# A change to a kernel

A Trainium2 kernel in Tile for eight cores. Each change is traced through the code before it is run; then its result is given, and at the end why.

## The inputs

From the reference program:

~~~python
kernel_name = 'mk_xattn_ffn_d1_seqx_r8_cacaa6'
~~~

The reference program's inputs, by name, type and shape, before any split over the cores:

~~~text
x: bfloat16 [128, 64, 128]
ctx_1024: bfloat16 [128, 64, 128]
L0_xattn_w: bfloat16 [1, 1, 128]
L0_xattn_u: bfloat16 [1, 1, 128]
L0_ffn_Ws1: bfloat16 [128, 512]
L0_ffn_bs1: bfloat16 [512]
L0_ffn_Ws2: bfloat16 [256, 128]
L0_ffn_bs2: bfloat16 [128]
L0_ffn_We1: bfloat16 [12, 128, 768]
L0_ffn_be1: bfloat16 [12, 768]
L0_ffn_We2: bfloat16 [12, 384, 128]
L0_ffn_be2: bfloat16 [12, 128]
L0_ffn_Wr: bfloat16 [128, 12]
L0_ffn_br: bfloat16 [12]
~~~

## The kernel

This version passes the check below.

~~~python
import concourse.tile as tile
from concourse import mybir, bass
from concourse.libnrt import PhysicalAddress, logical_to_physical_core_id
from concourse.replica_groups import get_dma_mask_from_physical
dt = mybir.dt
AF = mybir.ActivationFunctionType
OP = mybir.AluOpType
AX = mybir.AxisListType
F32, BF, FH = dt.float32, dt.bfloat16, dt.float16
E, CAP, TAU, OVF = 12, 256, 1.5, 13
def input_shard_spec():
    s = ("core_a", "core_b", "hbm")
    return {"x": (s, None, None), "ctx_1024": (s, None, None)}
def kernel(tc, ins, outs):
    nc = tc.nc
    V, A, T, G = nc.vector, nc.scalar, nc.tensor, nc.gpsimd
    out = outs[0]
    with (
        tc.tile_pool(name="sb", bufs=1) as sb,
        tc.tile_pool(name="wk", bufs=2) as wk,
        tc.tile_pool(name="pacc", bufs=1, space=bass.MemoryType.PSUM) as pacc,
        tc.tile_pool(name="ps", bufs=6, space=bass.MemoryType.PSUM) as ps,
    ):
        def bank(shape, dtype=F32):
            return ps.tile(shape, dtype, name="bk", tag="bk")
        c_sb = [sb.tile([128, 4, 128], BF, name="c_sb%d" % h) for h in range(2)]
        x_sb = [sb.tile([128, 4, 128], BF, name="x_sb%d" % h) for h in range(2)]
        tokv = lambda t: t.rearrange("b t d -> (b t) d").rearrange("(h p k) d -> h p k d", h=2, k=4)
        wu = sb.tile([128, 2], BF, name="wu")
        nc.scalar.dma_start(wu[:, 0:1], ins["L0_xattn_w"].rearrange("a b c -> c (a b)"))
        nc.scalar.dma_start(c_sb[1][:], tokv(ins["ctx_1024"])[1])
        A.preload_act_table_set("natural_log_exp_and_others")
        nc.sync.dma_start(c_sb[0][:], tokv(ins["ctx_1024"])[0])
        nc.sync.dma_start(x_sb[0][:], tokv(ins["x"])[0])
        nc.sync.dma_start(wu[:, 1:2], ins["L0_xattn_u"].rearrange("a b c -> c (a b)"))
        nc.sync.dma_start(x_sb[1][:], tokv(ins["x"])[1])
        wr = sb.tile([128, E], BF, name="wr")
        nc.sync.dma_start(wr[:], ins["L0_ffn_Wr"][:])
        ws1 = sb.tile([128, 512], BF, name="ws1")
        nc.sync.dma_start(ws1[:], ins["L0_ffn_Ws1"][:])
        ws2 = sb.tile([128, 2, 128], BF, name="ws2")
        nc.sync.dma_start(ws2[:], ins["L0_ffn_Ws2"].rearrange("(p c) d -> p c d", c=2))
        bs1 = sb.tile([128, 2, 2], BF, name="bs1")
        nc.sync.dma_start(bs1[:], ins["L0_ffn_bs1"].rearrange("(a p c) -> p a c", a=2, c=2))
        be1 = sb.tile([E, 768], BF, name="be1")
        nc.sync.dma_start(be1[:], ins["L0_ffn_be1"][:])
        brow = sb.tile([128, 14, 128], BF, name="brow")
        w1 = sb.tile([128, E, 768], BF, name="w1")
        w2 = sb.tile([128, E, 3, 128], BF, name="w2")
        for q in range(4):
            s = slice(3 * q, 3 * q + 3)
            nc.sync.dma_start(w1[:, s, :], ins["L0_ffn_We1"][s].rearrange("e d h -> d e h"))
            nc.sync.dma_start(w2[:, s], ins["L0_ffn_We2"][s].rearrange("e (p c) d -> p e c d", c=3))
        ones = sb.tile([128, 128], BF, name="ones")
        ident = sb.tile([128, 128], BF, name="ident")
        V.memset(ones[:], 1.0)
        G.affine_select(ident[:], ones[:], [[1, 128]], OP.is_equal, 0.0, base=0, channel_multiplier=-1)
        W = sb.tile([128, 9, 128], BF, name="W")
        G.tensor_copy(W[:, 3, :], ident[:])
        G.tensor_copy(W[:, 5, :], ident[:])
        V.memset(brow[:].rearrange("p a b -> p (a b)").bitcast(F32), 0.0)
        onf = sb.tile([128, 256], F32, name="onf")
        V.memset(onf[:], 1.0)
        eps = sb.tile([128, 1], F32, name="eps")
        V.memset(eps[:], 1e-5)
        neg = sb.tile([128, 1], F32, name="neg")
        V.memset(neg[:], -1.0)
        idx = sb.tile([128, 208], dt.uint16, name="idx")
        V.memset(idx[:, 192:208], 0)
        nc.sync.dma_start(brow[0:1, 0:12, :], ins["L0_ffn_be2"][:].unsqueeze(0))
        nc.sync.dma_start(brow[0:1, 13, 0:E], ins["L0_ffn_br"][:].unsqueeze(0))
        nc.sync.dma_start(brow[0:1, 12, :], ins["L0_ffn_bs2"][:].unsqueeze(0))
        c128 = sb.tile([128, 1], F32, name="c128")
        V.memset(c128[:], 128.0)
        U = sb.tile([128, 128], BF, name="U")
        G.affine_select(U[:], ones[:], [[1, 128]], OP.is_gt, 0.0, base=0, channel_multiplier=-1)
        io12 = sb.tile([128, E], F32, name="io12")
        G.iota(io12[:], [[1, E]], base=0, channel_multiplier=0, allow_small_or_imprecise_dtypes=True)
        vals = [sb.tile([128, 2, 8], FH, name="vals%d" % h) for h in range(2)]
        for h in range(2):
            G.iota(vals[h][:, 0, :], [[128, 4], [0, 2]], base=1 + 512 * h, channel_multiplier=1, allow_small_or_imprecise_dtypes=True)
        PE, ACT, DVE = mybir.EngineType.PE, mybir.EngineType.Activation, mybir.EngineType.DVE
        io256 = sb.tile([128, 256, 8], FH, name="io256")
        R = sb.tile([128, 8, 8, 16], FH, name="R")
        iof = sb.tile([128, 640], FH, name="iof")
        flg = sb.tile([128, 2, 4, 2], BF, name="flg")
        late = sb.tile([1, 1], dt.int32, name="late")
        bsc = sb.tile([128, 2, 2], F32, name="bsc")
        def moreconst():
            G.iota(io256[:], [[1, 256], [0, 8]], base=0, channel_multiplier=0, allow_small_or_imprecise_dtypes=True)
            G.tensor_copy(R[:], ident[:].rearrange("p (m q) -> p m q", m=8).unsqueeze(2).to_broadcast([128, 8, 8, 16]))
            G.iota(iof[:], [[1, 640]], base=0, channel_multiplier=0, allow_small_or_imprecise_dtypes=True)
            G.tensor_copy(bsc[:], bs1[:])
        with tc.manual_schedule(engines={PE, ACT, DVE}):
            warm = bank([128, 512])
            ewp = sb.tile([128, 5], F32, name="ewp")
            dk = sb.tile([128, 256], F32, name="dk")
            acc = [pacc.tile([128, 4, 128], F32, name="acc%d" % h) for h in range(2)]
            S = [sb.tile([128, 4, 2, 128], BF, name="S%d" % h) for h in range(2)]
            FF = [sb.tile([128, 258], BF, name="FF%d" % h) for h in range(2)]
            GG = [sb.tile([128, 258], BF, name="GG%d" % h) for h in range(2)]
            xT = [sb.tile([128, 4, 128], BF, name="xT%d" % h) for h in range(2)]
            xTa = sb.tile([128, 8, 128], BF, name="xTa")
            t = {}
            def tl(name, h, shape, dtype=F32):
                t[name, h] = sb.tile(shape, dtype, name="%s_%d" % (name, h))
                return t[name, h]
            def turn(h):
                t["cT", h] = bank([128, 4, 128], BF)
                for b in range(4):
                    T.transpose(t["cT", h][:, b, :], c_sb[h][:, b, :], ident[:])
            def addx(h):
                T.matmul(acc[h][:], ident[:], x_sb[h][:], start=True, stop=False, skip_group_check=True)
            def ek(h):
                A.activation(S[h][:, :, 0, :], t["cT", h][:], AF.Exp)
            def pv(h):
                V.tensor_tensor(S[h][:, :, 1, :], t["cT", h][:], S[h][:, :, 0, :], OP.mult)
            def zs(h):
                z = t["z", h] = bank([128, 2, 256])
                for d in range(2):
                    for b in range(4):
                        T.matmul(z[:, d, :], W[:, b if d == 0 else 3 - b, :], S[h][:, b, :, :], start=(b == 0), stop=(b == 3))
            def scan(h):
                z = t["z", h]
                V.tensor_tensor_scan(FF[h][:, 1:257], dk[:], z[:, 0, :], 0.0, OP.mult, OP.add)
                V.tensor_tensor_scan(GG[h][:, 255::-1], dk[:], z[:, 1, ::-1], 0.0, OP.mult, OP.add)
                V.memset(FF[h][:, 0:256:16], 0.0)
                V.memset(GG[h][:, 16:258:16], 0.0)
            def stat(h, tag, src, bs):
                if ("st" + tag, h) not in t:
                    tl("st" + tag, h, [128, 4, 6])
                    tl("mv" + tag, h, [128, 4, 2])
                for b in bs:
                    V.bn_stats(t["st" + tag, h][:, b, :], src(b))
            def aggr(h, tag):
                for b in range(4):
                    V.bn_aggr(t["mv" + tag, h][:, b, :], t["st" + tag, h][:, b, :])
            def stats1(h, bs=range(4)):
                stat(h, "1", lambda b: x_sb[h][:, b, :], bs)
            def stats2(h, bs=range(4)):
                stat(h, "2", lambda b: t["xb", h][b // 2][:, b % 2, :], bs)
            def rstd(h, tag):
                rs = tl("rs" + tag, h, [128, 4])
                A.activation(rs[:], t["mv" + tag, h][:, :, 1], AF.Ln, bias=eps[:])
                A.activation(rs[:], rs[:], AF.Exp, scale=-0.5)
            def er(h):
                rs, mv = t["rs1", h], t["mv1", h]
                rn, mr = tl("rn", h, [128, 4]), tl("mr", h, [128, 4])
                tl("er", h, [128, 4, 128])
                G.tensor_scalar(rn[:], rs[:], -1.0, None, OP.mult)
                G.tensor_tensor(mr[:], mv[:, :, 0], rs[:], OP.mult)
            def er2(h, bs=range(4)):
                for b in bs:
                    A.activation(t["er", h][:, b, :], x_sb[h][:, b, :], AF.Exp, bias=t["mr", h][:, b:b + 1], scale=t["rn", h][:, b:b + 1])
            def loc(h, s):
                o = t["o%d" % s, h] = bank([128, 4, 128])
                for m in range(4):
                    T.matmul(o[:], S[h][:, m, s, :], W[:, 4 - m:8 - m, :], start=(m == 0), stop=False)
            def car(h, s):
                o = t["o%d" % s, h]
                T.matmul(o[:], FF[h][:, 128 * s:128 * s + 128], W[:, 5:9, :], start=False, stop=False)
                T.matmul(o[:], GG[h][:, 1 + 128 * s:129 + 128 * s], W[:, 0:4, :], start=False, stop=True)
            def den(h, bs=slice(0, 4)):
                if ("d2", h) not in t:
                    tl("d2", h, [128, 4, 128])
                    tl("res", h, [128, 4, 128], BF)
                V.scalar_tensor_tensor(t["d2", h][:, bs], t["er", h][:, bs], 1.0, t["o0", h][:, bs], OP.add, OP.mult)
            def inv(h, bs=slice(0, 4)):
                d2 = t["d2", h]
                A.activation(d2[:, bs], d2[:, bs], AF.Ln)
                A.activation(d2[:, bs], d2[:, bs], AF.Exp, scale=-1.0)
            def res(h, bs=slice(0, 4)):
                V.tensor_tensor(t["res", h][:, bs], t["o1", h][:, bs], t["d2", h][:, bs], OP.mult)
            hi, lo = slice(2, 4), slice(0, 2)
            def addx2(h):
                xb = t["xb", h] = [bank([128, 2, 128]), bank([128, 2, 128])]
                for i, bs in ((1, hi), (0, lo)):
                    T.matmul(xb[i][:], ident[:], x_sb[h][:, bs, :], start=True, stop=False)
            def add(h, bs):
                T.matmul(t["xb", h][bs.start // 2][:], ident[:], t["res", h][:, bs, :], start=False, stop=True)
            def addr(h):
                T.matmul(acc[h][:], ident[:], t["res", h][:], start=False, stop=False, skip_group_check=True)
            def shift(h):
                V.scalar_tensor_tensor(tl("nm", h, [128, 4])[:], t["mv2", h][:, :, 0], -1.0, t["rs2", h][:], OP.mult, OP.mult)
            def apply(h, eng):
                rs, xb, nm = t["rs2", h], t["xb", h], t["nm", h]
                if ("xf", h) not in t:
                    tl("xf", h, [128, 4, 128], BF)
                    t["xp", h] = bank([128, 4, 128], BF)
                for b in (2, 3) if eng is A else (0, 1):
                    xf, rb, nb = t["xf", h][:, b, :], rs[:, b:b + 1], nm[:, b:b + 1]
                    if eng is A:
                        A.activation(xf, xb[1][:, b % 2, :], AF.Identity, bias=nb, scale=rb)
                    else:
                        V.tensor_scalar(xf, xb[0][:, b, :], rb, nb, OP.mult, OP.add)
            def turn2(h):
                for b in (2, 0, 3, 1):
                    T.transpose(t["xp", h][:, b, :], t["xf", h][:, b, :], ident[:])
            def evac(h):
                V.tensor_copy(xT[h][:], t["xp", h][:])
                G.tensor_copy(xTa[:, 4 * h:4 * h + 4, :], xT[h][:])
            def logit(h):
                lp = t["lp", h]
                for b in range(4):
                    T.matmul(lp[:, b, :], xT[h][:, b, :], wr[:], start=False, stop=(b == 3))
            def prelogit(h):
                lp = t["lp", h] = bank([128, 4, E])
                T.matmul(lp[:], ones[:], brow[:, 13:14, 0:E].to_broadcast([128, 4, E]), start=True, stop=False)
            def top(h, bs=range(4)):
                if 0 in bs:
                    tl("m8", h, [128, 4, 8])
                for b in bs:
                    V.max(t["m8", h][:, b, :], t["lp", h][:, b, :])
            def where(h):
                mi = tl("mi", h, [128, 4, 8], dt.uint32)
                for b in range(4):
                    V.max_index(mi[:, b, :], t["m8", h][:, b, :], t["lp", h][:, b, :])
            def onehot(h):
                oh = tl("oh", h, [128, 4, 2, E], BF)
                V.tensor_tensor(oh[:], io12[:].unsqueeze(1).unsqueeze(1).to_broadcast([128, 4, 2, E]), t["mi", h][:, :, 0:2].unsqueeze(3).to_broadcast([128, 4, 2, E]), OP.is_equal)
            def mark(h):
                oh = t["oh", h]
                V.tensor_tensor(tl("mk", h, [128, 4, E], BF)[:], oh[:, :, 0], oh[:, :, 1], OP.add)
            def weights(h):
                m8 = t["m8", h]
                ed = tl("ed", h, [128, 4])
                G.tensor_tensor(ed[:], m8[:, :, 0], m8[:, :, 1], OP.subtract)
                A.activation(ed[:], ed[:], AF.Tanh, scale=0.5 / TAU)
                G.tensor_scalar(vals[h][:, 1, 0::2], ed[:], 0.5, 0.5, OP.mult, OP.add)
                G.tensor_scalar(vals[h][:, 1, 1::2], ed[:], -0.5, 0.5, OP.mult, OP.add)
            def precum():
                cum = t["cum", 1] = bank([128, 5, E])
                for b in range(4):
                    T.matmul(cum[:], ones[:], t["mk", 0][:, b:b + 1, :].to_broadcast([128, 5, E]), start=(b == 0), stop=False)
            def cumul(h):
                mk = t["mk", h]
                if h == 0:
                    t["cum", 0] = bank([128, 5, E])
                cum = t["cum", h]
                T.matmul(cum[:, 0:4, :], U[:], mk[:], start=(h == 0), stop=False)
                for k in (2, 1, 0):
                    n = 4 if h and k == 0 else 3 - k
                    T.matmul(cum[:, k + 1:k + 1 + n, :], ones[:], mk[:, k:k + 1, :].to_broadcast([128, n, E]), start=False, stop=(k == 0))
            def fill():
                sh = tl("sh", 1, [128, E], BF)
                A.activation(sh[:], t["cum", 1][:, 4, :], AF.Relu, bias=c128[:], scale=-1.0)
                T.matmul(t["cum", 1][:, 1:4, :], ident[:], sh[:].unsqueeze(1).to_broadcast([128, 3, E]), start=False, stop=True, skip_group_check=True)
            def payload(h):
                Bm = tl("Bm", h, [128, 2, 8, E], FH)
                G.tensor_tensor(Bm[:], t["oh", h][:].rearrange("p b k e -> p (b k) e").unsqueeze(1).to_broadcast([128, 2, 8, E]), vals[h][:].unsqueeze(3).to_broadcast([128, 2, 8, E]), OP.mult)
            def place(h, step):
                if step == 0:
                    tmp = tl("tmp", h, [128, 4, 2, E])
                    V.tensor_tensor(tmp[:], t["cum", h][:, 0:4, :].unsqueeze(2).to_broadcast([128, 4, 2, E]), t["oh", h][:], OP.mult)
                    return
                qv = tl("qv", h, [128, 4, 2], FH)
                with nc.allow_low_precision("slot positions are integers below 2048"):
                    V.reduce_sum(qv[:], t["tmp", h][:], AX.X)
            def flag(h):
                if h == 0:
                    G.tensor_scalar(flg[:, 0, 0:3], t["qv", 0][:, 0:3], 128.0, None, OP.is_ge)
                    G.tensor_scalar(flg[:, 0, 3:4], t["qv", 0][:, 3:4], 256.0, None, OP.is_ge)
                else:
                    G.tensor_scalar(flg[:, 1], t["qv", 1][:], 256.0, None, OP.is_ge)
            def spread(h, part):
                lo = t["qv", h][:].rearrange("p b k -> p (b k)").unsqueeze(1)
                if part < 2:
                    if part == 0:
                        tl("am", h, [128, 128, 8], FH)
                    s = slice(4 * part, 4 * part + 4)
                    V.tensor_tensor(t["am", h][:, :, s], io256[:, 128 * h:128 * h + 128, 0:4], lo[:, :, s].to_broadcast([128, 128, 4]), OP.is_equal)
                else:
                    am2, o, j = tl("am2", h, [128, 128, 2], FH), 128 - 128 * h, 6 - 6 * h
                    V.tensor_tensor(am2[:], io256[:, o:o + 128, 0:2], lo[:, :, j:j + 2].to_broadcast([128, 128, 2]), OP.is_equal)
            def slots(h, part):
                if part < 2:
                    for j in range(4 * part, 4 * part + 4):
                        T.matmul(tp[:, h, :, :], t["am", h][:, :, j], t["Bm", h][:, :, j, :], start=(h + j == 0), stop=False, skip_group_check=True)
                else:
                    for j in range(2):
                        T.matmul(tp[:, 1 - h, :, :], t["am2", h][:, :, j], t["Bm", h][:, :, 6 - 6 * h + j, :], start=False, stop=(h == 1 and j == 1), skip_group_check=True)
            acts = [[sb.tile([128, 512], BF, name="acts%d%d" % (h, c)) for c in range(2)] for h in range(2)]
            def supg(h, c):
                t["pg", h, c] = bank([128, 512])
                T.matmul(t["pg", h, c][:], ws1[:, 256 + c:512:2], xT[h][:], start=True, stop=True)
            def supa(h, c):
                t["pa", h, c] = bank([128, 512])
                T.matmul(t["pa", h, c][:], ws1[:, c:256:2], xT[h][:], start=True, stop=True)
            def sup(h, c):
                supg(h, c)
                supa(h, c)
            def sact(h, c):
                gl = t["gls", h, c] = sb.tile([128, 512], BF, name="gls%d%d" % (h, c))
                A.activation(gl[:], t["pg", h, c][:], AF.Gelu, bias=bsc[:, 1, c:c + 1])
            def smul(h, c):
                V.scalar_tensor_tensor(acts[h][c][:], t["pa", h, c][:], bsc[:, 0, c:c + 1], t["gls", h, c][:], OP.add, OP.mult)
            def sdown(h):
                T.matmul(acc[h][:], ones[:], brow[:, 12:13, :].to_broadcast([128, 4, 128]), start=False, stop=False, skip_group_check=True)
                for b in range(4):
                    for c in range(2):
                        T.matmul(acc[h][:, b, :], acts[h][c][:, 128 * b:128 * b + 128], ws2[:, c, :], start=False, stop=False, skip_group_check=True)
            bcol = sb.tile([128, 72], F32, name="bcol")
            def bias(cols):
                for i in range(6):
                    o = (i // 3) * 384 + i % 3
                    T.matmul(cols[:, 12 * i:12 * i + 12], be1[:, o:o + 382:3], ident[0:E, 0:E], start=True, stop=True)
            def warmup(to, n):
                for _ in range(n):
                    T.matmul(to, ones[:], ones[:], start=True, stop=True)
            def ews(j, c, k):
                A.activation(ewp[:, j:j + 1], wu[:, c:c + 1], AF.Exp, scale=k)
            def diag(blk, j):
                V.tensor_scalar(W[:, blk, :], ident[:], ewp[:, j:j + 1], None, OP.mult)
            warmup(warm[:, 0:128], 18)
            turn(0)
            for j in range(4):
                ews(j, 0, float(j + 1))
            ek(0)
            for blk, j in ((2, 0), (1, 1), (0, 2)):
                diag(blk, j)
            turn(1)
            stats1(0, (0,))
            pv(0)
            ek(1)
            ews(4, 1, 1.0)
            A.activation(dk[:], onf[:], AF.Copy, scale=ewp[:, 3:4])
            stats1(0, (1,))
            pv(1)
            warmup(warm[:, 0:128], 8)
            zs(0)
            zs(1)
            stats1(0, (2, 3))
            aggr(0, "1")
            rstd(0, "1")
            er(0)
            diag(4, 4)
            V.tensor_copy(W[:, 6:9, :], W[:, 2::-1, :])
            V.memset(dk[:, ::16], 0.0)
            stats1(1)
            aggr(1, "1")
            er2(0)
            rstd(1, "1")
            er(1)
            moreconst()
            loc(0, 0)
            scan(0)
            loc(1, 0)
            scan(1)
            er2(1)
            car(0, 0)
            car(1, 0)
            den(0)
            den(1, hi)
            den(1, lo)
            inv(0)
            loc(0, 1)
            car(0, 1)
            loc(1, 1)
            car(1, 1)
            inv(1, hi)
            inv(1, lo)
            res(0)
            addx2(0)
            add(0, hi)
            add(0, lo)
            addx2(1)
            res(1, hi)
            add(1, hi)
            res(1, lo)
            add(1, lo)
            addx(0)
            addx(1)
            addr(0)
            addr(1)
            stats2(0)
            aggr(0, "2")
            rstd(0, "2")
            stats2(1, (2, 3, 0))
            shift(0)
            stats2(1, (1,))
            apply(0, A)
            prelogit(0)
            aggr(1, "2")
            apply(0, V)
            rstd(1, "2")
            turn2(0)
            shift(1)
            apply(1, A)
            apply(1, V)
            A.preload_act_table_set("gelu_and_others")
            evac(0)
            turn2(1)
            logit(0)
            prelogit(1)
            evac(1)
            top(0)
            where(0)
            logit(1)
            top(1, (0, 1))
            onehot(0)
            top(1, (2, 3))
            mark(0)
            where(1)
            weights(0)
            payload(0)
            cumul(0)
            precum()
            onehot(1)
            place(0, 0)
            mark(1)
            place(0, 1)
            sup(0, 0)
            cumul(1)
            weights(1)
            payload(1)
            fill()
            sact(0, 0)
            sup(0, 1)
            sact(0, 1)
            tp4 = bank([128, 512])
            tp = tp4[:, 0:48].rearrange("p (a b e) -> p a b e", a=2, b=2)
            spread(0, 0)
            spread(0, 2)
            place(1, 0)
            spread(0, 1)
            place(1, 1)
            flag(0)
            flag(1)
            slots(0, 0)
            slots(0, 2)
            slots(0, 1)
            spread(1, 0)
            slots(1, 0)
            spread(1, 2)
            slots(1, 2)
            spread(1, 1)
            slots(1, 1)
            t16 = sb.tile([128, 2, E], FH, name="t16")
            A.activation(t16[:], tp[:, :, 0, :], AF.Relu, bias=neg[:])
            smul(0, 0)
            ip = bank([128, 512])
            supg(1, 0)
            for m in range(8):
                T.matmul(ip[:, 0:192].rearrange("p (e i m) -> p i e m", i=2, m=8)[:, :, :, m], R[:, m, :, :].rearrange("p a q -> p (a q)"), t16[:], start=True, stop=True)
            T.matmul(ip[:, 192:208], ones[:], flg[:].rearrange("p h b k -> p (h b k)"), start=True, stop=True)
            bias(ip[:, 208:280])
            A.activation(idx[:, 0:192], ip[:, 0:192], AF.Copy)
            smul(0, 1)
            tk = sb.tile([128, 2, E], F32, name="tk")
            V.tensor_scalar(tk[:, 0, :], tp[:, 0, 0, :], -1.0, None, OP.add)
            V.tensor_scalar(tk[:, 1, :], tp[:, 1, 0, :], -385.0, None, OP.add)
            tw = sb.tile([128, 2, E], F32, name="tw")
            V.tensor_copy(tw[:], tp[:, :, 1, :])
            V.reduce_max(late[:], ip[0:1, 192:208], AX.X)
            V.tensor_copy(bcol[:], ip[:, 208:280])
            supa(1, 0)
            supg(1, 1)
            supa(1, 1)
            for c in range(2):
                sact(1, c)
                smul(1, c)
            b1 = lambda i, e: bcol[:, 12 * i + e:12 * i + e + 1]
            xflat = xTa[:].rearrange("p b q -> p (b q)")
            def up(e):
                xg = wk.tile([128, 258], BF, name="xg", bufs=3)
                G.indirect_copy(xg[:], xflat, idx[:, 16 * e:16 * e + 17], True)
                act = t["act", e] = wk.tile([128, 3, CAP], BF, name="act", bufs=3)
                for c in range(3):
                    hp = bank([128, 2, CAP])
                    if e + c == 0:
                        warmup(hp[:, 0, 0:128], 6)
                    T.matmul(hp[:, 1, :], w1[:, e, 384 + c:768:3], xg[:, :CAP], start=True, stop=True)
                    T.matmul(hp[:, 0, :], w1[:, e, c:384:3], xg[:, :CAP], start=True, stop=True)
                    gl = wk.tile([128, CAP], BF, name="gl", bufs=4)
                    A.activation(gl[:], hp[:, 1, :], AF.Gelu, bias=b1(3 + c, e))
                    V.scalar_tensor_tensor(act[:, c, :], hp[:, 0, :], b1(c, e), gl[:], OP.add, OP.mult)
            def down(e):
                act = t["act", e]
                yp = bank([128, 2, 128])
                yw = t["yw", e] = wk.tile([128, 2, 128], BF, name="yw", bufs=3)
                for i in range(2):
                    T.matmul(yp[:, i, :], ones[:], brow[:, e, :], start=True, stop=False)
                    for c in range(3):
                        T.matmul(yp[:, i, :], act[:, c, 128 * i:128 * i + 128], w2[:, e, c, :], start=False, stop=(c == 2))
                for i in range(2):
                    A.activation(yw[:, i, :], yp[:, i, :], AF.Copy, scale=tw[:, i, e:e + 1])
            def onto(e):
                for i in range(2):
                    cm = t["cm", e, i] = wk.tile([128, 640], BF, name="cm", bufs=6)
                    V.tensor_scalar(cm[:], iof[:], tk[:, i, e:e + 1], None, OP.is_equal)
            def combine(e):
                for i in range(2):
                    for b in range(5):
                        T.matmul(acc[(3 * i + b) // 4][:, (3 * i + b) % 4, :], t["cm", e, i][:, 128 * b:128 * b + 128], t["yw", e][:, i, :], start=False, stop=(e == E - 1 and i == 1), skip_group_check=True)
            def dense(e, h, wd):
                act = wk.tile([128, 3, 512], BF, name="dact", bufs=1)
                one = lambda ap, i: ap[:, bass.ds(e + i, 1)]
                flat = lambda ap: ap.rearrange("p a c -> p (a c)")
                src = xflat[:, 512 * h:512 * h + 512]
                for c in range(3):
                    g, a = bank([128, 512]), bank([128, 512])
                    T.matmul(g[:], flat(w1[:, bass.ds(e, 1), 384 + c:768:3]), src, start=True, stop=True)
                    T.matmul(a[:], flat(w1[:, bass.ds(e, 1), c:384:3]), src, start=True, stop=True)
                    gl = wk.tile([128, 512], BF, name="dgl", bufs=2)
                    A.activation(gl[:], g[:], AF.Gelu, bias=one(bcol, 12 * (3 + c)))
                    V.scalar_tensor_tensor(act[:, c, :], a[:], one(bcol, 12 * c), gl[:], OP.add, OP.mult)
                y = bank([128, 4, 128])
                yw = wk.tile([128, 4, 128], BF, name="dyw", bufs=1)
                for b in range(4):
                    T.matmul(y[:, b, :], ones[:], flat(brow[:, bass.ds(e, 1), :]), start=True, stop=False)
                    for c in range(3):
                        T.matmul(y[:, b, :], act[:, c, 128 * b:128 * b + 128], flat(w2[:, bass.ds(e, 1), c, :]), start=False, stop=(c == 2))
                for b in range(4):
                    A.activation(yw[:, b, :], y[:, b, :], AF.Copy, scale=one(wd, 12 * (4 * h + b)))
                T.matmul(acc[h][:], ident[:], yw[:], start=False, stop=False, skip_group_check=True)
            def overflow():
                some = nc.values_load(late[0:1, 0:1], min_val=0, max_val=1024)
                with tc.If(some > 0):
                    wd = sb.tile([128, 96], F32, name="wd")
                    md = sb.tile([128, 96], BF, name="md")
                    nd = sb.tile([1, E, 2], dt.int32, name="nd")
                    fd = sb.tile([1, 3, E], F32, name="fd")
                    lim = sb.tile([1, 2], dt.int32, name="lim")
                    dr = sb.tile([128, 2, 8, E], F32, name="dr")
                    cp = bank([128, E, 2, 4])
                    for h in range(2):
                        V.tensor_tensor(dr[:, h], t["Bm", h][:, 1], flg[:, h].rearrange("p b k -> p (b k)").unsqueeze(2).to_broadcast([128, 8, E]), OP.mult)
                    V.tensor_tensor(wd[:].rearrange("p (h b e) -> p h b e", h=2, b=4), dr[:, :, 0:8:2], dr[:, :, 1:8:2], OP.add)
                    V.tensor_scalar(md[:], wd[:], 0.0, None, OP.is_gt)
                    T.matmul(cp[:], ones[:], md[:].rearrange("p (b e) -> p e b", b=8), start=True, stop=True)
                    V.reduce_sum(fd[:, 0, :], cp[0:1].rearrange("p e h b -> p e (h b)"), AX.X)
                    with nc.allow_low_precision("counts and expert numbers are small integers"):
                        V.reduce_sum(nd[:], cp[0:1], AX.X)
                        V.tensor_scalar(fd[:, 0, :], fd[:, 0, :], 0.0, None, OP.is_gt)
                        V.scalar_tensor_tensor(fd[:, 1, :], io12[0:1], 1.0, fd[:, 0, :], OP.add, OP.mult)
                        V.scalar_tensor_tensor(fd[:, 2, :], io12[0:1], -float(E), fd[:, 0, :], OP.add, OP.mult)
                        V.reduce_max(lim[:, 1:2], fd[:, 1, :], AX.X)
                        V.tensor_reduce(fd[:, 0, 0:1], fd[:, 2, :], AX.X, OP.min)
                        V.tensor_scalar(lim[:, 0:1], fd[:, 0, 0:1], float(E), None, OP.add)
                    first = nc.values_load(lim[0:1, 0:1], min_val=0, max_val=E - 1)
                    last = nc.values_load(lim[0:1, 1:2], min_val=0, max_val=E)
                    with tc.For_i(first, last, 1) as e:
                        for h in (1, 0):
                            n = nc.values_load(nd[0:1, bass.ds(e, 1), h], (PE, ACT, DVE), min_val=0, max_val=512)
                            with tc.If(n > 0):
                                dense(e, h, wd)
            for e in range(E + 2):
                if e == OVF:
                    overflow()
                if e < E:
                    up(e)
                if 1 <= e <= E:
                    onto(e - 1)
                if e < 2:
                    sdown(e)
                if 1 <= e <= E:
                    down(e - 1)
                if e >= 2:
                    combine(e - 2)
        o = sb.tile([128, 2, 512], BF, name="o")
        A.activation(o[:, 0, :], acc[0][:].rearrange("p b d -> p (b d)"), AF.Copy)
        V.tensor_copy(o[:, 1, :], acc[1][:].rearrange("p b d -> p (b d)"))
        every = [sb.tile([128, 2, 512], BF, name="every%d" % q) for q in range(7)]
        outv = out.rearrange("b t d -> (b t) d").rearrange("(r h p k) d -> r p h (k d)", r=8, h=2, p=128)
        with tc.collective(replica_groups=[list(range(8))], shared_outs=[t[:] for t in every], sems=7) as cc:
            for arm in tc.SwitchCoreId([mybir.EngineType.Pool, mybir.EngineType.SP]):
                r = arm.logical % 8
                here = arm.pa.phys
                cores = [logical_to_physical_core_id(arm.logical - r + q, arm.node_id_4) for q in range(8)]
                if r == 0:
                    cc.wait_entry_barrier(synchronizes=[t[:] for t in every])
                    nc.sync.dma_start(outv[0], o[:])
                    for q in (1, 3, 5, 4, 7, 2, 6):
                        inc = bin(get_dma_mask_from_physical(cores[q], here)).count("1")
                        cc.wait_inc(cc.sems[q - 1], inc, acquire=[every[q - 1][:]])
                        nc.sync.dma_start(outv[q], every[q - 1][:])
                else:
                    to = PhysicalAddress.from_phys(cores[0], node_id=arm.node_id_4)
                    cc.remote_dma(every[r - 1][:], o[:], remote_sem=cc.sems[r - 1],
                                  pid=to.pnc, routing_id=to.rid, dma_engine_mask=get_dma_mask_from_physical(here, cores[0]))
~~~

## The check

Each version is built for the chip and then run in the instruction-level simulator with its race detector on. The run must end, and the outputs must be finite and agree with the reference within bounds. A version can fail by a data race, a semaphore race, a deadlock, NaN or inf, wrong values, a read of memory that it has not written, or a refusal by the build. The simulator fills memory that was never written with NaN and refuses most reads of bytes that still belong to an earlier tile. Tile gives a tile its slot at its first write; tiles of one tag take their slots in the order in which the code first writes them, while other ready work may be reordered; a deadlock over slots is found when the kernel is built.

## Change 1, to the kernel above

~~~diff
--- before.py
+++ after.py
@@ -7,7 +7,7 @@
 OP = mybir.AluOpType
 AX = mybir.AxisListType
 F32, BF, FH = dt.float32, dt.bfloat16, dt.float16
-E, CAP, TAU, OVF = 12, 256, 1.5, 13
+E, CAP, TAU = 12, 256, 1.5
 def input_shard_spec():
     s = ("core_a", "core_b", "hbm")
     return {"x": (s, None, None), "ctx_1024": (s, None, None)}
@@ -458,12 +458,13 @@
             supa(1, 1)
             for c in range(2):
                 sact(1, c)
-                smul(1, c)
             b1 = lambda i, e: bcol[:, 12 * i + e:12 * i + e + 1]
             xflat = xTa[:].rearrange("p b q -> p (b q)")
+            def gather(e):
+                xg = t["xg", e] = wk.tile([128, 258], BF, name="xg", bufs=3)
+                G.indirect_copy(xg[:], xflat, idx[:, 16 * e:16 * e + 17], True)
             def up(e):
-                xg = wk.tile([128, 258], BF, name="xg", bufs=3)
-                G.indirect_copy(xg[:], xflat, idx[:, 16 * e:16 * e + 17], True)
+                xg = t["xg", e]
                 act = t["act", e] = wk.tile([128, 3, CAP], BF, name="act", bufs=3)
                 for c in range(3):
                     hp = bank([128, 2, CAP])
@@ -544,11 +545,16 @@
                             n = nc.values_load(nd[0:1, bass.ds(e, 1), h], (PE, ACT, DVE), min_val=0, max_val=512)
                             with tc.If(n > 0):
                                 dense(e, h, wd)
+            gather(0)
+            gather(1)
+            overflow()
+            smul(1, 0)
+            smul(1, 1)
             for e in range(E + 2):
-                if e == OVF:
-                    overflow()
                 if e < E:
                     up(e)
+                if e < E - 2:
+                    gather(e + 2)
                 if 1 <= e <= E:
                     onto(e - 1)
                 if e < 2:
~~~

### Trace

1. The hunks, in order.
   - Header: the constant `OVF` goes.
   - Shared expert: `smul(1, c)` leaves the `sact(1, c)` loop. It touches `acts[1][c]`, `gls1c` and the `bk` banks `pa(1,0)` and `pa(1,1)`.
   - `up`: its `indirect_copy` moves into a new `gather(e)`, which stores the tile as `t["xg", e]` (tag `xg`, three slots).
   - Loop head: `gather(0)`, `gather(1)`, `overflow()`, `smul(1, 0)` and `smul(1, 1)` stand before the loop. The `e == OVF` call goes, and `gather(e + 2)` follows `up(e)` for e below 10.

2. Names. `OVF` was read only by `if e == OVF:`, which is removed too. `E, CAP, TAU = 12, 256, 1.5` has three values for three names. `t["xg", e]` does not collide with any key such as `("act", e)` or `("cm", e, i)`. The later `t[:] for t in every` sits in a comprehension with its own scope.

3. Does each `up(e)` find its gather? `gather(0)` and `gather(1)` precede the loop. Trip 0 runs `up(0)`, then `gather(2)`; trip 5 runs `up(5)`, then `gather(7)`; trip 9 runs `up(9)`, then `gather(11)`. Trips 10 and 11 add none, since 10 < 10 is false. All of 0 to 11 are made once, each before its reader.

4. Slots of `xg`. Numbers 0, 1 and 2 fill the three slots. `gather(3)`, in trip 1, needs a slot back; tile 0's only readers are the six matmuls of `up(0)`, issued in trip 0. In trip 9, `gather(11)` needs tile 8's slot, whose readers are in `up(8)`. No gather waits on work written behind it, so this tag cannot close a cycle.

5. Operands of the early gathers. `idx[:, 0:192]` is written by `A.activation(idx[:, 0:192], ip[:, 0:192], AF.Copy)` and columns 192 to 207 by the memset. Gather 11 reads columns 176 to 192, inside 208. `xTa` is written by both `evac` calls. Everything is in SBUF, so GpSimd touches no PSUM. The destination is all 258 columns and readers take `xg[:, :CAP]`.

6. Does `overflow` now read anything not yet written?
   - `late` comes from `V.reduce_max(late[:], ip[0:1, 192:208], AX.X)` and `bcol` from the copy after it.
   - `flg` comes from `flag(0)` and `flag(1)`, and `t["Bm", h]` from `payload`.
   - `w1`, `w2`, `brow`, `io12` and `xTa` are all written far above.

   `lim` and `nd` are written inside the block before their loads. Every source precedes the call under its own name, and Tile adds the semaphores.

7. Does the earlier position spoil the accumulation in `acc`? `dense` ends with `T.matmul(acc[h][:], ident[:], yw[:], start=False, ...)`. The bank was opened by `addx(h)` with `start=True` over all 512 columns, and `addr` already adds to it. The Trainium skill's PSUM page says a matmul without the first flag adds where the bit is set, and the bits are set here. `sdown` and `combine` also use `start=False` on `acc`, so the sum only changes order. The final `stop=True` still comes last, and the same skill page gives that flag no observable effect.

8. The banks are the serious question: `pa(1,0)` and `pa(1,1)` now stay live across the whole `If`, because their only readers, the two `smul(1, c)`, follow it on the manually ordered DVE. Can `overflow` finish without those two slots?
   The six most recent `bk` tiles by first write are `tp4`, `pg(1,0)`, `ip`, `pa(1,0)`, `pg(1,1)` and `pa(1,1)`. `supg(1, 0)` writes before the loop that first writes `ip`.
   - `tp4` is last read by the `tw` copy, before the call.
   - `ip` is last read by the `bcol` copy, before the call.
   - `pg(1,0)` and `pg(1,1)` are last read by `sact(1, 0)` and `sact(1, 1)`, before the call.

   So four slots can be returned without `smul`.

9. Demand inside the block, by hand. `cp` takes one slot and is finished by `V.reduce_sum(nd[:], cp[0:1], AX.X)` before the loop. In `dense`, c=0 takes g and a, c=1 takes another two, and four are held. For c=2, PE waits for c=0's pair: g is freed by the Gelu and `scalar_tensor_tensor`'s end frees a. Both come from c=0 matmuls already issued, so they run. `y` needs c=1's g, freed the same way, and its own reader is the four Copy activations. The next h repeats this from released slots. Two slots would do, and four exist.

10. That rests on slots being picked from those free. If they were dealt in strict rotation, `cp` would take `tp4`'s, c=0 would take those of `pg(1,0)` and `ip`, and c=1's g would want `pa(1,0)`'s. Its release is behind the `If`, which would be a deadlock. Tile allocates from a free pool at first write, so released slots elsewhere serve and the rotation reading is not how the slots are given. This closes the step, though it is the place with least margin.

11. After the `If`, `smul(1, 0)` reads `pa(1,0)`, `gls10` and `bsc`, all written before the block, and writes `acts[1][0]`. The first reader of that is `sdown(1)` in trip 1. PE may already be writing `hp` of `up(0)`, but a live tile keeps its own bank, so a DVE read of `pa` cannot share a bank with it. If all free slots fill, the smuls need nothing from PE and release two more.

12. The `xg` tiles cross the `If` unread. The block has no GpSimd compute and no tile of tag `xg`; its `dact`, `dgl` and `dyw` tags are separate. DVE neighbours of the moved `smul` have their edges tracked as tile accesses. `dense` uses Gelu and Copy, as the surrounding code does. No new bytes are allocated.

13. Weighing. No unwritten read, no illegal operand and no changed sum appeared. The riskiest new access is the pair of `pa` banks held over the overflow block, closed by the early readers `sact(1, c)`, `V.tensor_copy(tw[:], ...)` and `V.tensor_copy(bcol[:], ...)`, which leave four free banks. The forecast is a pass, with a build-time slot deadlock as the main residual risk.

Verdict before the run: it passes the check (chance of passing: 74 in 100).

### Result

The version deadlocked.

~~~text
concourse.bass_interp.DeadlockException: Deadlock detected!
Tile bk_626 (needed by I-619, BassTileConditionalBlock from kernel.py::519) is waiting for a slot of tag 'bk' (without tag= or offset=, a tile's tag is its name) of pool 'ps' (bufs=6); only 2 of that tag's slots are held (by bk_591, bk_595), but this control-flow block can't start until as many are free as its body uses.
Tile xg_853 (needed by I-854, InstIndirectCopy from kernel.py::465) is waiting for a slot of tag 'xg' (without tag= or offset=, a tile's tag is its name) of pool 'wk' (bufs=3); all of that tag's slots are held by xg_601, xg_603, xg_823.
If the tiles on a line above must be live at the same time, raise bufs= for their tag or give some of them another tag.
Core 0, ins I-796, InstTensorScalarPtr from kernel.py::296 deadlocked waiting for instruction I-619, BassTileConditionalBlock from kernel.py::519 to start in instruction I-796
Core 0, ins I-797, InstTensorScalarPtr from kernel.py::296 deadlocked waiting for instruction I-796, InstTensorScalarPtr from kernel.py::296 to start in instruction I-797
Core 0, ins I-800, InstMatmult from kernel.py::309 deadlocked waiting for instruction I-619, BassTileConditionalBlock from kernel.py::519 to start in instruction I-800
Core 0, ins I-800, InstMatmult from kernel.py::309 deadlocked waiting for instruction I-717, InstMatmult from kernel.py::511 to start in instruction I-800
Core 0, ins I-800, InstMatmult from kernel.py::309 deadlocked waiting for instruction I-631, InstMatmult from kernel.py::531 to start in instruction I-800
Core 0, ins I-800, InstMatmult from kernel.py::309 deadlocked waiting for instruction I-775, InstMatmult from kernel.py::511 to start in instruction I-800
Core 0, ins I-801, InstMatmult from kernel.py::309 deadlocked waiting for instruction I-800, InstMatmult from kernel.py::309 to start in instruction I-801
[cut]
~~~

## Trying a fix

The message says that the conditional block I-619 cannot start: tag `bk` has six slots, bk_591 and bk_595 hold two, and the block waits until as many are free as its body uses. The two are likely `pa(1,0)` and `pa(1,1)`, whose readers `smul(1, 0)` and `smul(1, 1)` now stand behind `overflow()`. The body calls `bank` once for `cp` and seven times in each of two `dense` calls, 15 tiles, so it likely wants all six slots; steps 8 to 10 counted slot by slot and found four enough. I-796 of the `smul` line 296 waits for I-619, which closes the cycle. The xg_853 line follows: `up(0)` is stuck behind the block. The message is cut. Both products must run before the block; the early call and gathers can stay.

~~~diff
--- before.py
+++ after.py
@@ -548,7 +548,7 @@
             gather(0)
             gather(1)
-            overflow()
             smul(1, 0)
             smul(1, 1)
+            overflow()
             for e in range(E + 2):
                 if e < E:
~~~

With both `smul` calls ahead of `overflow()`, every earlier `bk` tile has its last reader before the block, so all six slots can be free when it starts. The products need only `pa`, `gls10`, `gls11` and `bsc`, written before. The two `xg` tiles still cross the block, but its body uses no `xg` tile, and their readers follow. The remaining risk is a second fault in the early block, such as its additions to `acc` before `sdown`; a pass is likely. Chance of passing: 90 in 100.

The patched version passed the check.

The run confirms that a pass needs no more than both products ahead of the block; it was not run on a chip. The message shows that four free slots were too few, so the body requires at least five; whether it requires all six stays unproven. The patch cures the cycle and keeps the early gathers and the early `overflow()`, but gives up the products behind the block. "Both products must run before the block" says more than the runs show: with this body at least one had to, and one alone was not tried.

## Why change 1 failed

The deciding rule is the message's: a control-flow block "can't start until as many are free as its body uses". A reader written behind the block on the manually ordered DVE therefore cannot supply a slot for its entry. Before the change both `smul(1, c)` preceded the loop and `overflow()` came at trip 13, so no `bk` tile waited for a reader behind the block.

On a chip. The build stops while the instructions are being ordered, so no program exists and nothing reaches a chip.

The trace in hindsight. Step 8 found the right tiles and the right count, "four slots can be returned without `smul`". Steps 9 and 10 then closed the matter wrongly. "Two slots would do, and four exist" assumed that the block draws banks one at a time while its own matmuls and readers release them. That recycling cannot help the entry.

Step 10 tested only rotation against a free pool, and never asked about entry. The block's `bank` calls, set against the four slots left, showed the danger, given that an `If` is scheduled as one discrete unit.

Step 13 repeats the error when it counts the risk as closed by four free banks, though it does name a build-time slot deadlock as the main residual risk. Step 11's "the smuls need nothing from PE and release two more" is true after the `If`, which is the case it describes, but gives no help at the entry. In the patched version the same two calls release their banks before it. Step 4's tag `xg` is not the root: with its gathers left where they were, the patched version passed.

To carry over. When a control-flow block stands ahead of the last readers of tiles in a tag that its body also uses, compare the slots that can be free at its entry with what the whole body uses, not with what it could recycle as it runs.
